# A change to a kernel

A Trainium2 kernel in raw Bass. Each change is traced through the code before it is run; then its result is given, and at the end why.

## The kernel

This version passes the check below. Parts that the changes do not touch are left out, as marked.

~~~python
from contextlib import ExitStack, contextmanager
import numpy as np
import concourse.bass as bass
import concourse.mybir as mybir
F32 = mybir.dt.float32
F32R = mybir.dt.float32r
BF16 = mybir.dt.bfloat16
I32 = mybir.dt.int32
U32 = mybir.dt.uint32
ALU = mybir.AluOpType
ACT = mybir.ActivationFunctionType
AX = mybir.AxisListType
P = 128
BATCH, SEQ, EMB = 4, 512, 256
TOKENS = BATCH * SEQ
TILES = TOKENS // P
ROWS = SEQ // P
KC = EMB // P
EXPERTS, TOPK = 32, 4
SLOT_TILES = 96
SLOTS = SLOT_TILES * P
USED_TILES = (TOKENS * TOPK + EXPERTS * (P - 1)) // P
UNROLL = 4
STEPS = 8
# ... lines 25 to 30 stand in the diff
GROUPS1 = 4
MASKED = -1e30
PARTS_AT, W_PARTS_AT = 1024, 2 * KC * SEQ
# ... lines 34 to 40 stand in the diff
    for n, w in _CONST.items():
        if n == name:
# ... lines 43 to 48 left out
def make_buffers(nc, ctx):
    s = Buffers()
    def sb(name, shape, dt=F32):
        t = ctx.enter_context(nc.sbuf_tensor(name, shape, dt))
        return t
    s.const = sb("const", [P, CONST_W])
    s.identb = sb("identb", [P, P], BF16)
    s.maskb = sb("maskb", [P, P], BF16)
# ... lines 57 to 63 stand in the diff
    big_a_at = nc.sbuf_base
    s.big_a = sb("big_a", [P, 80 * 256])
    s.parts = nc.alloc_sbuf_tensor_at("parts", [P, PARTS_W], F32R, offset=big_a_at + 4 * PARTS_AT)
    s.parts1 = nc.alloc_sbuf_tensor_at("parts1", [P, 8 * SEQ], F32R, offset=big_a_at + 4 * 2 * SEQ)
    s.big_b = sb("big_b", [P, 32 * 256])
    probs_at = nc.sbuf_base
    s.probs = sb("probs", [P, 2, 1280])
# ... lines 71 to 75 left out
    s.wq = sb("wq", [P, 2, KC, P])
# ... lines 77 to 79 left out
    s.kh = sb("kh", [P, TILES, 2 * H0])
    s.weight = sb("weight", [P, TILES, TOPK])
# ... lines 82 to 87 stand in the diff
    s.rsum = sb("rsum", [P, 2, ROWS])
    s.stats = sb("stats", [P, TILES, 6])
    s.meanvar = sb("meanvar", [P, TILES, 2])
    s.rstd = sb("rstd", [P, TILES])
    s.ps = [ctx.enter_context(nc.psum_tensor(f"bank{i}", [P, 512], F32)) for i in range(8)]
# ... lines 93 to 105 left out
    s.gath = [s.big_a[:, at:at + UNROLL * EMB].rearrange("p (j e) -> p j e", j=UNROLL) for at in (0, 64 * 256)]
    return s
@contextmanager
def signals(nc, tag):
    made = []
    def sem(name):
        made.append(nc.alloc_semaphore(name=f"{name}_{tag}"))
        return made[-1]
# ... lines 114 to 116 left out
class Link:
    def __init__(self, eng, sem):
        self.eng, self.sem, self.n = eng, sem, 0
    def __call__(self, ins):
        self.n += 1
        ins.then_inc(self.sem, 1)
        self.eng.wait_ge(self.sem, self.n)
# ... lines 124 to 133 stand in the diff
        x_ins = [x_in] + [sem(f"x_in0_{i}") for i in range(1, 4)]
        block = ctx.enter_context(nc.Block())
        @block.sync
        def _(sp):
            xv = d["x"].rearrange("(t p) e -> p t e", p=P)
            sp.dma_start(s.x[:, 0:4], xv[:, 0:4]).then_inc(x_ins[0], 16)
            small = const_at("cos0")[0]
            sp.dma_start(s.const[:, 0:small], d["const"][:, 0:small]).then_inc(const_in, 16)
            for c in range(1, 4):
                sp.dma_start(s.x[:, 4 * c:4 * c + 4], xv[:, 4 * c:4 * c + 4]).then_inc(x_ins[c], 16)
            sp.dma_start(wcat, d["wcat0"].rearrange("(k p) n -> p k n", p=P)).then_inc(w_in, 16)
# ... lines 145 to 155 stand in the diff
        @block.vector
        def _(dve):
            def statistics(c):
# ... lines 159 to 161 left out
                for t in range(4 * c, 4 * c + 4):
                    dve.wait_ge(stat, t + 1)
                    nc.vector.bn_aggr(s.meanvar[:, t, :], s.stats[:, t, :]).then_inc(aggr, 1)
                dve.wait_ge(aggr, 4 * c + 4)
                nc.vector.tensor_scalar(s.rstd[:, 4 * c:4 * c + 4], s.meanvar[:, 4 * c:4 * c + 4, 1], 1e-5, None,
                                        ALU.add).then_inc(var_ready, 1)
            def normalise(c):
                dve.wait_ge(std_ready, c + 1)
                rstd = s.rstd[:, 4 * c:4 * c + 4]
# ... lines 171 to 177 stand in the diff
                statistics(c)
                normalise(c - 1)
            dve.wait_ge(const_in, 16)
            nc.vector.tensor_copy(s.identb[:], s.c("ident")).then_inc(cast, 1)
            nc.vector.tensor_copy(s.maskb[:], s.c("mask")).then_inc(cast, 1)
            nc.vector.tensor_copy(s.beforeb[:], s.c("before")).then_inc(cast, 1)
            nc.vector.tensor_copy(s.onesb[:], s.c("ones")).then_inc(cast, 1)
# ... lines 185 to 192 left out
        def _(act):
            for c in range(4):
                act.wait_ge(var_ready, c + 1)
                rstd = s.rstd[:, 4 * c:4 * c + 4]
                nc.scalar.activation(rstd, rstd, ACT.Sqrt).then_inc(std_ready, 1)
            for g in range(TILES // 4 * KC):
                act.wait_ge(turned, g + 1)
                nc.scalar.activation(s.xnT[:, g % KC, g // KC * 512:(g // KC + 1) * 512], s.ps[g % 4][:, :],
                                     ACT.Copy).then_inc(xnT_ready, 1)
            for g in range(TILES // 2):
                act.wait_ge(proj_done, 2 * g + 2)
                src = s.ps[4 + g % 4][:, 0:2 * PROJ0].rearrange("p (t n) -> p t n", t=2)
                nc.scalar.activation(s.vp[:, 2 * g:2 * g + 2, :], src[:, :, PV0:PV0 + D0], ACT.Copy).then_inc(vp_out, 1)
        @block.tensor
        def _(pe):
# ... lines 208 to 235 left out
GAIN_AT, PROJ_AT, ROUTE_AT = 0, 4096, 5120
# ... lines 237 to 240 left out
    at = TAIL1
# ... lines 242 to 248 left out
    at = 0
# ... lines 250 to 253 left out
    nw, gate, sg, su, sd = views
# ... lines 255 to 258 left out
    at = b % 2 * 4 * SEQ
    return [s.parts1[:, at + i * SEQ:at + (i + 1) * SEQ] for i in range(4)]
def route_block(nc, s, d, layer, xs_zeroed=None):
    n = TILES * EXPERTS
    at = ROUTE_AT
# ... lines 264 to 272 left out
    picked = [te(scratch()) for _ in range(TOPK)]
# ... lines 274 to 276 left out
    top, arg, argf = tk(scratch(TILES * 8)), tk(scratch(TILES * 8).bitcast(U32)), tk(scratch(TILES * 8))
    slot_f, shifted_top = scratch(TOPK * TILES), tk(scratch(TOPK * TILES))
# ... lines 279 to 281 left out
    tile_col = scratch(1)
    assert at <= 48 * 256
    def over_experts(a):
        return a.unsqueeze(2).to_broadcast([P, TILES, EXPERTS])
# ... lines 286 to 292 stand in the diff
        proj, gate = kg[:, :, 0:2 * H0], kg[:, :, 2 * H0:4 * H0]
        mag, logf, soft, cum = (te(s.big_a[:, GAIN_AT + i * ng:GAIN_AT + (i + 1) * ng]) for i in range(4))
        khT = s.probs[0:H0, :, :].rearrange("p a n -> p (a n)")[:, 0:TOKENS]
# ... lines 296 to 298 left out
    else:
        _, _, sg, su, sd = shared_weights(s)
# ... lines 301 to 308 left out
    with signals(nc, f"r{layer}") as sem, ExitStack() as ctx:
        row_read = sem("row_read")
        dlink, top_ready, weights_exp, many_ready, counted, ranked = map(
            sem, ("dlink", "top", "weights_exp", "many", "counted", "ranked"))
        ntile_ready, ends_done, col_ready, row_done, slots_done = map(sem, ("ntile", "ends", "col", "row", "slots"))
        logf_ready, soft_ready, summed, exp_ready, gained, kh_ready, kh_turned, khT_ready, kh_out = map(
            sem, ("logf", "soft", "summed", "expcum", "gained", "kh", "kh_turned", "khT", "kh_out"))
        alink, kp_done, kp_out, kp_ready = map(sem, ("alink", "kp_done", "kp_out", "kp_ready"))
        projected, taken, gated, silu_done, hid_ready, down_done, x_added = map(
            sem, ("projected", "taken", "gated", "silu", "hid", "down", "x_added"))
# ... lines 319 to 324 stand in the diff
            def _(sp):
                gu, dn = d["gu1"].rearrange("(k p) n -> p k n", p=P), d["dn1"]
                sp.dma_start(s.dn1[:, EARLY_DN1:], dn[:, EARLY_DN1:]).then_inc(early_in, 16)
                sp.dma_start(s.gu1[:, 1, EARLY_GU1:], gu[:, 1, EARLY_GU1:]).then_inc(early_in, 16)
                for b in range(BATCH):
                    q_hi, q_lo, k_hi, k_lo = (a.bitcast(F32) for a in parts1(s, b))
                    stack = d["stack1"][b]
                    sp.wait_ge(high_ready, 2 * b + 2)
                    sp.dma_start(stack[0, :, 0], q_hi).then_inc(stored[b % 2], 16)
                    sp.dma_start(stack[2, :, 0], q_hi).then_inc(stored[b % 2], 16)
                    sp.dma_start(stack[0, :, 1], k_hi).then_inc(stored[b % 2], 16)
                    sp.dma_start(stack[1, :, 1], k_hi).then_inc(stored[b % 2], 16)
                    sp.wait_ge(low_ready, 2 * b + 2)
                    sp.dma_start(stack[1, :, 0], q_lo).then_inc(stored[b % 2], 16)
                    sp.dma_start(stack[2, :, 1], k_lo).then_inc(stored[b % 2], 16)
                for i in range(2):
                    sp.wait_ge(stored[i], 16 * 6 * BATCH // 2)
                sp.wait_ge(early_in, 32)
        if layer == 0:
            @block.sync
            def _(sp):
# ... lines 346 to 352 stand in the diff
                h = D0 // 2
# ... lines 354 to 362 left out
            else:
                def split_low(b):
# ... lines 365 to 368 left out
                    nc.gpsimd.tensor_tensor(q_lo, q_full, q_hi.bitcast(F32), ALU.subtract).then_inc(low_ready, 1)
# ... lines 370 to 375 stand in the diff
                    split_low(b)
                for k in range(TOPK):
                    pool.wait_ge(moved[k], 16 * EARLY_TILES)
        @block.scalar
        def _(act):
# ... lines 381 to 400 left out
            else:
                def split_high(b):
                    q_hi, _, k_hi, _ = parts1(s, b)
# ... lines 404 to 419 left out
        def _(pe):
# ... lines 421 to 431 left out
            def ends():
                pe.wait_ge(ntile_ready, 1)
                nc.tensor.matmul(ENDS[:, :], ntile, s.c("before")[0:EXPERTS, 0:2 * EXPERTS],
# ... lines 435 to 441 stand in the diff
                    return a.rearrange("p (b i h) -> p b i h", b=BATCH, i=ROWS)
# ... lines 443 to 447 left out
                        mm = nc.tensor.matmul(SUMS[step][:, at + j * w:at + ROWS * w], s.c("ones"),
                                              flat[:, at:at + (ROWS - j) * w], start=False,
                                              stop=b == BATCH - 1 and j == ROWS - 1)
                mm.then_inc(summed, 1)
# ... lines 452 to 468 left out
                        mm = nc.tensor.transpose(s.ps[4 + c][0:H0, i * P:(i + 1) * P], s.kh[:, 4 * c + i, 0:H0], s.c("ident"))
# ... lines 470 to 517 left out
        def _(dve):
# ... lines 519 to 559 left out
            for k in range(TOPK):
                ins = v.tensor_tensor(onehot[k], over_tiles(s.c("iota")), over_experts(argf[:, :, k]), ALU.is_equal)
                if k % 2:
                    link(ins)
                    ins = v.tensor_tensor(pair[k // 2], onehot[k - 1], onehot[k], ALU.add)
# ... lines 565 to 570 stand in the diff
            if layer == 1:
                take(0)
# ... lines 573 to 589 left out
            link(v.tensor_scalar(ended, ENDS[:, 1:EXPERTS + 1], s.c("index"), None, ALU.is_le))
# ... lines 591 to 604 left out
            link(ins)
            slots = slot_f.rearrange("p (k t) -> p k t", k=TOPK)
# ... lines 607 to 616 stand in the diff
                hidden(b - 1)
                take(b)
# ... lines 619 to 624 stand in the diff
        nc.gpsimd.indirect_dma_start(
            out=d["xs"], out_offset=bass.IndirectOffsetOnAxis(ap=slot[:, k, t:t + 1], axis=0),
            in_=s.xn[:, t, :], in_offset=None, bounds_check=SLOTS - 1, oob_is_err=False,
        ).then_inc(scattered[k], 16)
ROW_AT = [0, P, 3 * P, 6 * P]
# ... lines 630 to 642 left out
QUERY_TERMS = [(k, wp, xp) for k in range(KC) for wp, xp in ((0, 0), (0, 1), (1, 0))]
LAST_BANKS = (5, 3, 4, 0)
def attention_block0(nc, s, d, rows, extra):
# ... lines 646 to 664 left out
    with signals(nc, f"a{rows[0]}") as sem, ExitStack() as ctx:
# ... lines 666 to 668 left out
        turned, out_a, weighted, o_ready = map(sem, ("turned", "outa", "weighted", "o_ready"))
        wout_done, x_added = map(sem, ("wout_done", "x_added"))
        w_in = [sem(f"wq_in{i}") for i in range(2)]
        kh_in = [sem(f"kh_in{i}") for i in range(2)]
        gathered = [sem(f"gathered{i}") for i in range(UNROLL)]
        gu_in, stat, aggr = map(sem, ("gu_in", "stat", "aggr"))
        block = ctx.enter_context(nc.Block())
        @block.sync
        def _(sp):
            wq = d["wq0"].rearrange("(h k p) n -> p h k n", k=KC, p=P)
            for u in range(NU):
                bi, h, par = u // H0, u % H0, u % 2
                if u >= 2:
                    sp.wait_ge(wlow, u - 1)
                sp.dma_start(s.wq[:, par], wq[:, h]).then_inc(w_in[par], 16)
                if u >= 2:
                    sp.wait_ge(k_ready, u - 1)
                b = rows[bi]
                sp.dma_start(s.khb[:, par], d["khT"][h:h + 1, b * SEQ:(b + 1) * SEQ].to_broadcast([P, SEQ])
                             ).then_inc(kh_in[par], 16)
            if extra == "scatter":
                sp.wait_ge(q_done, NU)
                sp.wait_ge(wout_done, ROWS * (len(rows) - 1))
                sp.dma_start(s.gu0, d["gu0"].rearrange("(k p) n -> p k n", p=P)).then_inc(gu_in, 16)
                sp.wait_ge(gu_in, 16)
# ... lines 694 to 911 left out
        def _(act):
# ... lines 913 to 932 left out
            def outs(u):
# ... lines 934 to 936 left out
                for j in TURN_ORDER:
# ... lines 938 to 940 left out
                    nc.scalar.activation(s.probsT[:, COL_AT[j]:COL_AT[j] + w], s.ps[bank][:, at:at + w], ACT.Copy,
                                         scale=s.kh[:, rows[bi] * ROWS + j, H0 + h:H0 + h + 1]).then_inc(out_a, 1)
# ... lines 943 to 962 left out
def expert_block(nc, s, d, layer):
# ... lines 964 to 970 stand in the diff
                       for i in range(3))
# ... lines 972 to 1001 stand in the diff
            def read_expert(i):
                pe.reg_load(expert[i % (LAG + 3)], s.tile_expert[0:1, i:i + 1])
            def expert_of(i):
                return pe.snap(expert[i % (LAG + 3)], min_val=0, max_val=EXPERTS - 1)
            def turn_rows(i, k):
                if k == 0:
                    pe.wait_ge(x_in[i % UNROLL], 16 * (i // UNROLL + 1))
# ... lines 1009 to 1027 left out
                nc.tensor.transpose(s.ps[4 + i % 2][0:inter, 0:P], hid[:, i % 2, :], s.c("ident")).then_inc(hid_turned, 1)
# ... lines 1029 to 1055 left out
        def _(act):
            def gate(i):
                act.wait_ge(gu_done, i + 1)
                if i >= 2:
                    act.wait_ge(hid_ready, i - 1)
                nc.scalar.activation(silu[:, i % 2, :], s.ps[2 + i % 2][:, 0:inter], ACT.Silu).then_inc(silu_done, 1)
            def out(i):
                j = i % UNROLL
# ... lines 1064 to 1079 stand in the diff
            def rowsT_out(i):
                dve.wait_ge(turned, i + 1)
                if i >= 2:
                    dve.wait_ge(gu_done, i - 1)
                v.tensor_copy(rowsT[:, i % 2, :], s.ps[i % 2][:, 0:EMB]).then_inc(rowsT_ready, 1)
            def hidden(i):
                dve.wait_ge(silu_done, i + 1)
                if i >= 2:
                    dve.wait_ge(hid_turned, i - 1)
                v.tensor_tensor(hid[:, i % 2, :], silu[:, i % 2, :], s.ps[2 + i % 2][:, inter:W], ALU.mult).then_inc(hid_ready, 1)
            def hidT_out(i):
                dve.wait_ge(hid_turned, i + 1)
# ... lines 1092 to 1104 stand in the diff
    return [a.rearrange("p (i n) -> p i n", i=ROWS) for a in (s.qT[:, 0], s.qT[:, 1], s.kT[:, 0], s.kT[:, 1])]
def norm_block1(nc, s, d):
    xn1 = s.big_a[:, 0:TILES * EMB].rearrange("p (t e) -> p t e", t=TILES)
    xfT = s.big_b[:, 0:KC * TOKENS].rearrange("p (k n) -> p k n", k=KC)
    nw, gate, sg, su, sd = shared_weights(s)
    rms = s.kh[:, 0, 0:TILES]
# ... lines 1111 to 1113 left out
    with signals(nc, "n1") as sem, ExitStack() as ctx:
        w_in, attn_in, var_ready, std_ready, rstd_ready, xn_ready = map(
            sem, ("w_in", "attn_in", "var", "std", "rstd", "xn"))
# ... lines 1117 to 1120 left out
        block = ctx.enter_context(nc.Block())
        @block.sync
        def _(sp):
            def kchunks(a):
                return a.rearrange("(k p) n -> p k n", p=P)
            def load(name, src, k=None):
                dst = attn1_view(s, name)
                sp.dma_start(dst if k is None else dst.rearrange("p (k n) -> p k n", k=k), src).then_inc(attn_in, 16)
# ... lines 1129 to 1145 left out
        def _(pool):
            add = nc.gpsimd.tensor_tensor
            link = Link(pool, plink)
            pool.wait_ge(attn_in, 16 * 10)
            link(add(wqs, raw_q[:, :, 0], raw_q[:, :, 1], ALU.add))
            link(add(wqs, wqs, raw_q[:, :, 2], ALU.add))
            link(add(wqs, wqs, raw_q[:, :, 3], ALU.add))
            link(add(bqs, bq[:, 0:1], bq[:, 1:2], ALU.add))
            link(add(bqs, bqs, bq[:, 2:3], ALU.add))
            link(add(bqs, bqs, bq[:, 3:4], ALU.add))
            for c in range(4):
                pool.wait_ge(xn_ready, 4 * c + 4)
                tiles = slice(4 * c, 4 * c + 4)
                link(add(s.x[:, tiles], s.x[:, tiles], xn1[:, tiles], ALU.add))
        @block.vector
        def _(dve):
# ... lines 1162 to 1165 left out
            v.reciprocal(s.rstd[:], s.rstd[:]).then_inc(rstd_ready, 1)
# ... lines 1167 to 1169 left out
            v.tensor_scalar(rms, rms, 1e-6, None, ALU.add).then_inc(ms_ready, 1)
            for t in range(TILES):
                v.tensor_scalar(xn1[:, t, :], s.x[:, t, :], s.meanvar[:, t, 0:1], s.rstd[:, t:t + 1],
                                ALU.subtract, ALU.mult).then_inc(xn_ready, 1)
            dve.wait_ge(rms_std, 1)
            v.reciprocal(rms, rms).then_inc(rms_ready, 1)
            dve.wait_ge(rms_ready, 1)
# ... lines 1177 to 1183 stand in the diff
        @block.scalar
        def _(act):
            a = nc.scalar.activation
            act.wait_ge(var_ready, 1)
            a(s.rstd[:], s.rstd[:], ACT.Sqrt).then_inc(std_ready, 1)
            act.wait_ge(ms_ready, 1)
            a(rms, rms, ACT.Sqrt).then_inc(rms_std, 1)
            for dst, turned, out in ((s.xnT, turned_n, xnT_ready), (xfT, turned_f, xfT_ready)):
                for g in range(TILES // 4 * KC):
                    act.wait_ge(turned, g + 1)
                    a(dst[:, g % KC, g // KC * 512:(g // KC + 1) * 512], s.ps[g % 4][:, :], ACT.Copy).then_inc(out, 1)
        @block.tensor
        def _(pe):
            def logits(c):
# ... lines 1198 to 1221 left out
def attention_block1(nc, s, d):
# ... lines 1223 to 1232 left out
    with signals(nc, "c") as sem, ExitStack() as ctx:
        scored, maxed, shift_ready, producted, score_ready, exped = map(
            sem, ("scored", "maxed", "shift", "producted", "score", "exped"))
        weighted, head_out, summed, recip_ready, normed, wo_done, x_added = map(
# ... lines 1237 to 1243 stand in the diff
            gu, dn = d["gu1"].rearrange("(k p) n -> p k n", p=P), d["dn1"]
            def load_stack(u):
                b, h = divmod(u, H1)
                for part in range(3):
                    sp.dma_start(s.stacks[part * HP1:(part + 1) * HP1, u % STACKS1].bitcast(F32),
                                 d["stack1"][b, part, h * HP1:(h + 1) * HP1].rearrange("l a n -> l (a n)")
                                 ).then_inc(stack_in[u % STACKS1], 16)
# ... lines 1251 to 1256 stand in the diff
                    z = a + EARLY_GU1 // 8
                    sp.dma_start(s.gu1[:, :, a:z], gu[:, :, a:z]).then_inc(w_in, 16)
                    sp.dma_start(s.gu1[:, 0, EARLY_GU1 + a:EARLY_GU1 + z], gu[:, 0, EARLY_GU1 + a:EARLY_GU1 + z]
                                 ).then_inc(w_in, 16)
                elif u < 12:
                    a = (u - 8) * EARLY_DN1 // 4
                    z = a + EARLY_DN1 // 4
                    sp.dma_start(s.dn1[:, a:z], dn[:, a:z]).then_inc(w_in, 16)
                if u + STACKS1 < NU:
                    sp.wait_ge(producted, u + 1)
                    load_stack(u + STACKS1)
# ... lines 1268 to 1273 stand in the diff
                for t, k in late[len(late) * u // NU:len(late) * (u + 1) // NU]:
                    scatter_tile(nc, s, d, 1, t, moved, (k,))
            for k in range(TOPK):
                pool.wait_ge(moved[k], 16 * (TILES - EARLY_TILES))
        @block.tensor
        def _(pe):
# ... lines 1280 to 1282 left out
            def mask(bank, at, w, stop, transposed):
# ... lines 1284 to 1394 left out
            v.tensor_copy(s.onesr[:], s.c("ones")).then_inc(ones_ready, 1)
# ... lines 1396 to 1403 left out
        def _(act):
            def exps(u):
                for n, (bank, tiles) in enumerate(SCORES1_T):
                    at, w = PROBS1_AT[n], sum(ROWS - j for j, _ in tiles) * P
                    act.wait_ge(score_ready, len(SCORES1_T) * u + n + 1)
                    if n == 0 and u >= 2:
                        act.wait_ge(weighted, u - 1)
                    nc.scalar.activation(probsT[u % 2][:, at:at + w], s.ps[bank][:, 0:w], ACT.Exp).then_inc(exped, 1)
            def head_of(u):
                b, h = divmod(u, H1)
                lanes = slice(h * HP1, (h + 1) * HP1)
                act.wait_ge(weighted, u + 1)
                if b >= 2 and h == 0:
                    act.wait_ge(wo_done, 2 * (b - 1))
                nc.scalar.activation(heads[b % 2][lanes], HEAD_BANK[lanes, :], ACT.Copy).then_inc(head_out, 1)
            for u in range(NU):
                exps(u)
# ... lines 1421 to 1457 stand in the diff
MAXED1 = {0: 1, 1: 3, 2: 4}
# ... lines 1459 to 1462 left out
def constants():
    i = np.arange(P)
    c = np.zeros((P, CONST_W), np.float32)
    def put(name, v):
        a, b = const_at(name)
        c[:, a:b] = v
    put("ident", np.eye(P))
    put("before", i[:, None] < i[None, :])
    put("upto", i[:, None] <= i[None, :])
    put("ones", 1.0)
# ... lines 1473 to 1478 stand in the diff
    put("cos0", np.tile(np.cos(ang), (2, 1)))
    put("sin0", np.concatenate([np.sin(ang), -np.sin(ang)]))
# ... lines 1481 to 1485 left out
    return c, np.concatenate(rotate1, axis=1).astype(np.float32)
def layout(inputs):
    w = {k: np.asarray(v) for k, v in inputs.items()}
# ... lines 1489 to 1494 stand in the diff
    out["wout0"] = w["L0_attn_Wout"].T
    out["gu0"] = w["L0_ffn_gate_up_proj"].transpose(1, 0, 2).reshape(EMB, EXPERTS * 2 * I0)
# ... lines 1497 to 1499 left out
    def spread(a, parts):
        picked = a[..., np.concatenate(parts)]
        return picked.reshape(*picked.shape[:-2], -1)
    wq = w["L1_attn_Wq"].reshape(EMB, H1, GROUPS1, D1).transpose(0, 2, 1, 3)
# ... lines 1504 to 1526 left out
def program(nc, d):
    with ExitStack() as ctx:
        s = make_buffers(nc, ctx)
        with signals(nc, "xs") as sem:
            xs_zeroed = sem("xs_zeroed")
# ... lines 1532 to 1541 left out
def kernel(**inputs):
    import concourse.bacc as bacc
    from concourse.bass_utils import run_bass_kernel_spmd
    arrays = layout(inputs)
# ... lines 1546 to 1552 stand in the diff
    result = run_bass_kernel_spmd(nc, [{f"in_{name}": a for name, a in arrays.items()}], core_ids=[0])
    return result.results[0]["out"].reshape(BATCH, SEQ, EMB)
~~~

## The check

Each version is built for the chip and then run in the instruction-level simulator with its race detector on. The run must end, and the outputs must be finite and agree with the reference within bounds. A version can fail by a data race, a semaphore race, a deadlock, NaN or inf, wrong values, a read of memory that it has not written, or a refusal by the build. The simulator fills memory that was never written with NaN and refuses most reads of bytes that still belong to an earlier tile.

## Change 1, to the kernel above

~~~diff
--- before.py
+++ after.py
@@ -25,6 +25,13 @@
 EARLY_TILES = 6
 CAP1 = 2 * TOKENS * TOPK // EXPERTS
 OUT_OF_RANGE = 1 << 16
+XW = EMB + 2 * TOPK
+EXPERT_AT, DEST_AT = EMB, EMB + TOPK
+TRASH = UNROLL * P
+PLACES = 8
+ZEROS = 16
+ZERO_W = SLOT_TILES * XW // ZEROS
+LAST_ROW_TILE = CAP1 // P - 1
 H0, D0, I0 = 16, 128, 96
 H1, D1, I1 = 4, 16, 128
 HP1 = 32
@@ -34,7 +41,7 @@
 PARTS_W = W_PARTS_AT + 2 * 2 * KC * P
 PV0, PKH0, PG0, PGATE0 = 0, D0, D0 + 2 * H0, D0 + 4 * H0
 PROJ0 = PGATE0 + EXPERTS
-_CONST = dict(ident=P, before=P, upto=P, ones=P, mask=P, iota=EXPERTS, index=1,
+_CONST = dict(ident=P, before=P, upto=P, ones=P, mask=P, iota=EXPERTS, index=1, trash=UNROLL,
               cos0=SEQ, sin0=SEQ)
 def const_at(name):
     at = 0
@@ -57,7 +64,7 @@
     s.beforeb = sb("beforeb", [P, P], BF16)
     s.onesb = sb("onesb", [P, P], BF16)
     s.x = sb("x_res", [P, TILES, EMB])
-    s.xn = sb("xn", [P, TILES, EMB])
+    s.xn = sb("xn", [P, TILES, XW])
     xnT_at = nc.sbuf_base
     s.xnT = sb("xnT", [P, KC, TOKENS])
     s.xlow = nc.alloc_sbuf_tensor_at("xlow", [P, KC, TOKENS], F32R, offset=xnT_at)
@@ -82,6 +89,10 @@
     s.slot_w = sb("slot_w", [P, TOPK, TILES], I32)
     s.slot_r = sb("slot_r", [P, TOPK, TILES], I32)
     s.tile_expert = sb("tile_expert", [1, SLOT_TILES], I32)
+    s.tile_tag = sb("tile_tag", [P, SLOT_TILES])
+    s.place = sb("place", [P, PLACES], I32)
+    s.place_f = sb("place_f", [P, UNROLL])
+    s.last_tile = sb("last_tile", [P, 1], I32)
     s.logits = sb("logits", [P, TILES, EXPERTS])
     s.negmax = sb("negmax", [P, 2, ROWS])
     s.psumrow = sb("sumrow", [P, 2, ROWS])
@@ -124,10 +135,10 @@
 def norm_block0(nc, s, d, xs_zeroed):
     wcat = s.big_a[:, 0:KC * PROJ0].rearrange("p (k n) -> p k n", k=KC)
     wk = key_weights(s)
-    zeros = s.big_a[:, 48 * 256:56 * 256]
+    zeros = s.big_a[:, 48 * 256:48 * 256 + ZERO_W]
     kg = s.big_a[:, 4096:4096 + TILES * 4 * H0].rearrange("p (t n) -> p t n", t=TILES)
     with signals(nc, "n0") as sem, ExitStack() as ctx:
-        const_in, x_in, w_in, zero_made = map(sem, ("const_in", "x_in0", "w_in0", "zero_made"))
+        const_in, x_in, w_in, dest_in, zero_made = map(sem, ("const_in", "x_in0", "w_in0", "dest_in", "zero_made"))
         cast, stat, aggr, var_ready, std_ready, rstd_ready, xn_ready = map(
             sem, ("cast", "stat0", "aggr0", "var0", "std0", "rstd0", "xn0"))
         turned, xnT_ready, proj_done, vp_out, kg_out = map(sem, ("turned0", "xnT0", "proj0", "vp_out", "kg_out"))
@@ -145,11 +156,13 @@
             sp.dma_start(s.const[:, small:], d["const"][:, small:]).then_inc(w_in, 16)
             sp.dma_start(wk, d["wk0"].rearrange("(k p) n -> p k n", p=P)).then_inc(w_in, 16)
             sp.dma_start(s.wout, d["wout0"].rearrange("(h p) n -> p h n", p=P)).then_inc(w_in, 16)
+            sp.dma_start(s.xn[:, :, DEST_AT:XW], d["dest"].rearrange("p (t k) -> p t k", t=TILES)).then_inc(dest_in, 16)
             sp.wait_ge(zero_made, 1)
             xs = d["xs"].rearrange("(p r) e -> p (r e)", p=P)
-            for c in range(12):
-                sp.dma_start(xs[:, 2048 * c:2048 * (c + 1)], zeros).then_inc(xs_zeroed, 16)
+            for c in range(ZEROS):
+                sp.dma_start(xs[:, ZERO_W * c:ZERO_W * (c + 1)], zeros).then_inc(xs_zeroed, 16)
             sp.wait_ge(w_in, 16 * 4)
+            sp.wait_ge(dest_in, 16)
         @block.gpsimd
         def _(pool):
             nc.gpsimd.memset(zeros, 0.0).then_inc(zero_made, 1)
@@ -171,7 +184,7 @@
                 nc.vector.reciprocal(rstd, rstd).then_inc(rstd_ready, 1)
                 dve.wait_ge(rstd_ready, c + 1)
                 for t in range(4 * c, 4 * c + 4):
-                    nc.vector.tensor_scalar(s.xn[:, t, :], s.x[:, t, :], s.meanvar[:, t, 0:1], s.rstd[:, t:t + 1],
+                    nc.vector.tensor_scalar(s.xn[:, t, 0:EMB], s.x[:, t, :], s.meanvar[:, t, 0:1], s.rstd[:, t:t + 1],
                                             ALU.subtract, ALU.mult).then_inc(xn_ready, 1)
             statistics(0)
             for c in range(1, 4):
@@ -286,7 +299,7 @@
     def over_tiles(a):
         return a.unsqueeze(1).to_broadcast([P, TILES, EXPERTS])
     RANK, small = s.ps[0], s.ps[1]
-    COUNT, ENDS, TILE_ROW = small[0:EXPERTS, 0:P], small[:, P:P + 2 * EXPERTS], small[0:1, 2 * P:2 * P + SLOT_TILES]
+    COUNT, ENDS, TILE_ROW = small[0:EXPERTS, 0:P], small[:, P:P + 2 * EXPERTS], small[:, 2 * P:2 * P + SLOT_TILES]
     if layer == 0:
         ng = TILES * 2 * H0
         kg = s.big_a[:, PROJ_AT:PROJ_AT + TILES * 4 * H0].rearrange("p (t n) -> p t n", t=TILES)
@@ -319,6 +332,7 @@
         moved = [sem(f"moved{k}") for k in range(TOPK)]
         rotated, high_ready, low_ready, early_in = map(sem, ("rotated", "high", "low", "early_in"))
         stored = [sem(f"stored{i}") for i in range(2)]
+        tagged, place_found = sem("tagged"), sem("place_found")
         block = ctx.enter_context(nc.Block())
         if layer == 1:
             @block.sync
@@ -346,7 +360,7 @@
                 sp.wait_ge(khT_ready, 4)
                 sp.dma_start(d["khT"], khT).then_inc(kh_out, 16)
                 sp.wait_ge(kh_out, 16)
-                sp.wait_ge(xs_zeroed, 16 * 12)
+                sp.wait_ge(xs_zeroed, 16 * ZEROS)
         @block.gpsimd
         def _(pool):
             if layer == 0:
@@ -370,6 +384,7 @@
                     nc.gpsimd.tensor_tensor(k_lo, k_full, k_hi.bitcast(F32), ALU.subtract).then_inc(low_ready, 1)
                 split_low(0)
                 pool.wait_ge(slots_done, 1)
+                pool.wait_ge(tagged, 1)
                 for b in range(1, BATCH):
                     for t in (2 * b - 2, 2 * b - 1):
                         scatter_tile(nc, s, d, 1, t, moved)
@@ -435,7 +450,8 @@
                                  start=True, stop=True).then_inc(ends_done, 1)
             def tile_row():
                 pe.wait_ge(col_ready, 1)
-                nc.tensor.matmul(TILE_ROW[:, :], tile_col[0:SLOT_TILES, :], s.c("ident")[0:SLOT_TILES, 0:SLOT_TILES],
+                nc.tensor.matmul(TILE_ROW[:, :], tile_col[0:SLOT_TILES, :].to_broadcast([SLOT_TILES, P]),
+                                 s.c("ident")[0:SLOT_TILES, 0:SLOT_TILES],
                                  start=True, stop=True).then_inc(row_done, 1)
             def running_sum(step, tri):
                 def by_row(a):
@@ -565,6 +581,8 @@
                     if k == TOPK - 1:
                         link(ins)
             v.tensor_tensor(many, pair[0], pair[1], ALU.add).then_inc(many_ready, 1)
+            v.tensor_scalar(s.xn[:, :, EXPERT_AT:DEST_AT], argf[:, :, 0:TOPK], float(1 + EXPERTS * layer), None,
+                            ALU.add).then_inc(tagged, 1)
             if layer == 0:
                 dve.wait_ge(exp_ready, 1)
                 v.tensor_tensor(logf, proj, cum, ALU.mult).then_inc(gained, 1)
@@ -607,10 +625,21 @@
             if layer == 0:
                 link(v.tensor_copy(s.slot_r[:], slots))
             else:
-                link(v.tensor_copy(s.slot_w[:], slots))
-                v.tensor_scalar(s.slot_r[:], s.slot_w[:], OUT_OF_RANGE - 1, None, ALU.bitwise_and).then_inc(slots_done, 1)
+                v.tensor_copy(s.slot_w[:], slots).then_inc(slots_done, 1)
+                kept = kept_weight(s)
+                v.scalar_tensor_tensor(out=kept[:], in0=slot_f.rearrange("p (k t) -> p t k", k=TOPK),
+                                       scalar=float(OUT_OF_RANGE), in1=s.weight[:], op0=ALU.is_lt, op1=ALU.mult)
+                offset_of = picked[0].rearrange("p t e -> p (t e)")[0:EXPERTS, 0:EXPERTS]
+                v.scalar_tensor_tensor(out=offset_of, in0=ENDS[0:EXPERTS, 0:EXPERTS], scalar=0.0,
+                                       in1=s.c("ident")[0:EXPERTS, 0:EXPERTS], op0=ALU.add, op1=ALU.mult,
+                                       accum_out=s.place_f[0:EXPERTS, 0:1]).then_inc(place_found, 1)
+                dve.wait_ge(place_found, 1)
+                v.tensor_scalar(s.last_tile[0:EXPERTS, :], s.place_f[0:EXPERTS, 0:1], float(LAST_ROW_TILE),
+                                float(USED_TILES - 1), ALU.add, ALU.min)
             dve.wait_ge(row_done, 1)
-            v.tensor_copy(s.tile_expert[:], TILE_ROW[:, :]).then_inc(row_read, 1)
+            if layer == 1:
+                link(v.tensor_scalar(s.tile_tag[:], TILE_ROW[:, :], float(1 + EXPERTS), None, ALU.add))
+            v.tensor_copy(s.tile_expert[:], TILE_ROW[0:1, :]).then_inc(row_read, 1)
             if layer == 0:
                 return
             for b in range(1, BATCH):
@@ -619,6 +648,11 @@
                 add_down(b - 1)
             hidden(BATCH - 1)
             add_down(BATCH - 1)
+def kept_weight(s):
+    return s.slot_r.bitcast(F32).rearrange("p k t -> p (k t)").rearrange("p (t k) -> p t k", k=TOPK)
+def route_scratch(s, i):
+    at = ROUTE_AT + i * TILES * EXPERTS
+    return s.big_a[:, at:at + TILES * EXPERTS].rearrange("p (t e) -> p t e", t=TILES)
 def scatter_tile(nc, s, d, layer, t, scattered, choices=range(TOPK)):
     slot = s.slot_r if layer == 0 else s.slot_w
     for k in choices:
@@ -964,7 +998,7 @@
     inter = I0 if layer == 0 else I1
     gu, dn = (s.gu0, s.dn0) if layer == 0 else (s.gu1, s.dn1)
     W = 2 * inter
-    rows_in = s.probs[:].rearrange("p a n -> p (a n)")[:, 0:UNROLL * EMB].rearrange("p (j e) -> p j e", j=UNROLL)
+    rows_in = s.probs[:].rearrange("p a n -> p (a n)")[:, 0:UNROLL * XW].rearrange("p (j e) -> p j e", j=UNROLL)
     rowsT = s.probsT[:, 0:2 * EMB].rearrange("p (j n) -> p j n", j=2)
     outs = s.rope.rearrange("p a (b e) -> p (a b) e", e=EMB)
     silu, hid, hidT = (s.khb.rearrange("p a n -> p (a n)")[:, 2 * P * i:2 * P * (i + 1)].rearrange("p (j n) -> p j n", j=2)
@@ -972,30 +1006,62 @@
     silu, hid = silu[:, :, 0:inter], hid[:, :, 0:inter]
     LAG, DOWN_CHUNKS = (8, 8) if layer == 0 else (2, 0)
     if layer == 0:
-        at = UNROLL * EMB
+        at = UNROLL * XW
         hidT = s.probs[:].rearrange("p a n -> p (a n)")[:, at:at + (LAG + 2) * P].rearrange("p (j n) -> p j n", j=LAG + 2)
     HELD = LAG + 2 if layer == 0 else 2
+    LAST_LAG, IN_FLIGHT = 7, 3
+    matched = s.wq[:].rearrange("p a k n -> p (a k n)")[:, 0:2 * TOPK].rearrange("p (j k) -> p j k", j=2)
     with signals(nc, f"e{layer}") as sem, ExitStack() as ctx:
         turned, rowsT_ready, gu_done, silu_done, hid_ready, hid_turned, hidT_ready, down_done, out_ready = map(
             sem, ("turned", "rowsT", "gu_done", "silu", "hid", "hid_turned", "hidT", "down", "out"))
         w_in = sem("w_in")
         x_in = [sem(f"x_in{j}") for j in range(UNROLL)]
         y_out = [sem(f"y_out{j}") for j in range(UNROLL)]
+        last_out = [sem(f"last_out{j}") for j in range(UNROLL)]
+        met, placed = sem("met"), sem("placed")
         block = ctx.enter_context(nc.Block())
         N = USED_TILES
         @block.sync
         def _(sp):
+            def last_row(i):
+                sp.wait_ge(out_ready, i + 1)
+                sp.dma_start(d["last"][i:i + 1, :], outs[P - 1:P, i % UNROLL]).then_inc(last_out[i % UNROLL], 16)
             for i in range(N):
                 if i >= UNROLL:
                     sp.wait_ge(turned, i - UNROLL + 1)
+                    if layer == 1:
+                        sp.wait_ge(met, i - UNROLL + 1)
                 sp.dma_start(rows_in[:, i % UNROLL], d["xs"][i * P:(i + 1) * P, :]).then_inc(x_in[i % UNROLL], 16)
                 if UNROLL - 1 <= i < UNROLL - 1 + DOWN_CHUNKS // 2:
                     for c in range(2):
                         w = EXPERTS * EMB // DOWN_CHUNKS
                         at = (2 * (i - UNROLL + 1) + c) * w
                         sp.dma_start(dn[:, at:at + w], d["dn0"][:, at:at + w]).then_inc(w_in, 16)
+                if layer == 1 and i >= LAST_LAG:
+                    last_row(i - LAST_LAG)
+            if layer == 1:
+                for i in range(N - LAST_LAG, N):
+                    last_row(i)
+                for j in range(UNROLL):
+                    sp.wait_ge(last_out[j], 16 * len(range(j, N, UNROLL)))
             if DOWN_CHUNKS:
                 sp.wait_ge(w_in, 16 * DOWN_CHUNKS)
+        if layer == 1:
+            @block.gpsimd
+            def _(pool):
+                for i in range(N):
+                    j = i % UNROLL
+                    pool.wait_ge(placed, i + 1)
+                    pool.wait_ge(out_ready, i + 1)
+                    if i >= IN_FLIGHT:
+                        ago = i - IN_FLIGHT
+                        pool.wait_ge(y_out[ago % UNROLL], 16 * (ago // UNROLL + 1))
+                    nc.gpsimd.indirect_dma_start(
+                        out=d["yk"], out_offset=bass.IndirectOffsetOnAxis(ap=s.place[:, i % PLACES:i % PLACES + 1], axis=0),
+                        in_=outs[:, j], in_offset=None,
+                    ).then_inc(y_out[j], 16)
+                for j in range(UNROLL):
+                    pool.wait_ge(y_out[j], 16 * len(range(j, N, UNROLL)))
         @block.tensor
         def _(pe):
             expert = [pe.alloc_register(f"expert{j}_e{layer}") for j in range(LAG + 3)]
@@ -1064,16 +1130,20 @@
                 act.wait_ge(down_done, i + 1)
                 if i >= UNROLL:
                     act.wait_ge(y_out[j], 16 * (i // UNROLL))
+                    if layer == 1:
+                        act.wait_ge(last_out[j], 16 * (i // UNROLL))
                 nc.scalar.activation(outs[:, j], s.ps[6 + i % 2][:, 0:EMB], ACT.Copy).then_inc(out_ready, 1)
-                act.wait_ge(out_ready, i + 1)
-                act.dma_start(d["ys"][i * P:(i + 1) * P, :], outs[:, j]).then_inc(y_out[j], 16)
+                if layer == 0:
+                    act.wait_ge(out_ready, i + 1)
+                    act.dma_start(d["ys"][i * P:(i + 1) * P, :], outs[:, j]).then_inc(y_out[j], 16)
             for i in range(N + LAG):
                 if i < N:
                     gate(i)
                 if i >= LAG:
                     out(i - LAG)
-            for j in range(UNROLL):
-                act.wait_ge(y_out[j], 16 * len(range(j, N, UNROLL)))
+            if layer == 0:
+                for j in range(UNROLL):
+                    act.wait_ge(y_out[j], 16 * len(range(j, N, UNROLL)))
         @block.vector
         def _(dve):
             v = nc.vector
@@ -1092,13 +1162,37 @@
                 if i >= HELD:
                     dve.wait_ge(down_done, i - HELD + 1)
                 v.tensor_copy(hidT[0:inter, i % HELD, :], s.ps[4 + i % 2][0:inter, 0:P]).then_inc(hidT_ready, 1)
+            def meet(i):
+                row = rows_in[:, i % UNROLL]
+                dve.wait_ge(x_in[i % UNROLL], 16 * (i // UNROLL + 1))
+                if i >= UNROLL:
+                    dve.wait_ge(placed, i - UNROLL + 1)
+                v.scalar_tensor_tensor(out=matched[:, i % 2], in0=row[:, EXPERT_AT:DEST_AT], scalar=s.tile_tag[:, i:i + 1],
+                                       in1=row[:, DEST_AT:XW], op0=ALU.is_equal, op1=ALU.mult,
+                                       accum_out=s.place_f[:, i % UNROLL:i % UNROLL + 1]).then_inc(met, 1)
+            def place(i):
+                if i >= PLACES:
+                    ago = i - PLACES
+                    dve.wait_ge(y_out[ago % UNROLL], 16 * (ago // UNROLL + 1))
+                dve.wait_ge(met, i + 1)
+                v.tensor_tensor(s.place[:, i % PLACES:i % PLACES + 1], s.place_f[:, i % UNROLL:i % UNROLL + 1],
+                                s.c("trash")[:, i % UNROLL:i % UNROLL + 1], ALU.max).then_inc(placed, 1)
+            if layer == 1:
+                for i in range(2):
+                    meet(i)
             for i in range(2):
                 rowsT_out(i)
+                if layer == 1:
+                    place(i)
             for i in range(N + 2):
                 if i < N:
                     hidden(i)
+                if layer == 1 and i + 2 < N:
+                    meet(i + 2)
                 if i + 2 < N:
                     rowsT_out(i + 2)
+                    if layer == 1:
+                        place(i + 2)
                 if 1 <= i < N + 1:
                     hidT_out(i - 1)
 def values1(s):
@@ -1177,7 +1271,7 @@
             dve.wait_ge(w_in, 16 * 5)
             for t in range(TILES):
                 dve.wait_ge(xn_ready, t + 1)
-                v.scalar_tensor_tensor(out=s.xn[:, t, :], in0=xn1[:, t, :], scalar=rms[:, t:t + 1], in1=nw,
+                v.scalar_tensor_tensor(out=s.xn[:, t, 0:EMB], in0=xn1[:, t, :], scalar=rms[:, t:t + 1], in1=nw,
                                        op0=ALU.mult, op1=ALU.mult).then_inc(xf_ready, 1)
             dve.wait_ge(logits_done, 1)
             v.tensor_copy(s.logits[:], s.ps[7][:, :].rearrange("p (t e) -> p t e", t=TILES)).then_inc(logits_out, 1)
@@ -1237,7 +1331,7 @@
             sem, ("weighted", "head_out", "summed", "recip", "normed", "wo_done", "x_added"))
         stack_in = [sem(f"stack_in{i}") for i in range(STACKS1)]
         moved = [sem(f"moved{i}") for i in range(TOPK)]
-        w_in, sums_in, ones_ready = sem("w_in"), sem("sums_in"), sem("ones_ready")
+        w_in, sums_in, ones_ready, dropped = sem("w_in"), sem("sums_in"), sem("ones_ready"), sem("dropped")
         block = ctx.enter_context(nc.Block())
         @block.sync
         def _(sp):
@@ -1251,6 +1345,7 @@
             for u in range(STACKS1):
                 load_stack(u)
             sp.dma_start(sums, d["sums1"]).then_inc(sums_in, 16)
+            sp.wait_ge(dropped, 2 * TOPK)
             for u in range(NU):
                 if u < 8:
                     a = u * EARLY_GU1 // 8
@@ -1268,6 +1363,14 @@
             sp.wait_ge(w_in, 16 * 20)
         @block.gpsimd
         def _(pool):
+            link = Link(pool, dropped)
+            full, part = route_scratch(s, 9), route_scratch(s, TOPK)
+            for k in range(TOPK):
+                w = s.weight[:, :, k].unsqueeze(2).to_broadcast([P, TILES, EXPERTS])
+                link(nc.gpsimd.tensor_tensor(part if k else s.logits[:], route_scratch(s, k), w, ALU.mult))
+                if k:
+                    link(nc.gpsimd.tensor_tensor(s.logits[:], s.logits[:], part, ALU.add))
+            link(nc.gpsimd.tensor_tensor(s.logits[:], s.logits[:], full, ALU.mult))
             late = [(t, k) for t in range(EARLY_TILES, TILES) for k in range(TOPK)]
             for u in range(NU):
                 pool.wait_ge(shift_ready, u + 1)
@@ -1421,37 +1524,95 @@
                 if u:
                     head_of(u - 1)
             head_of(NU - 1)
+DIAGONAL = (2, 3)
+LAST_SUM_BANKS = (4, 5, 6, 7, 0, 1, 2, 3)
 def combine_block1(nc, s, d):
-    gath = s.big_a[:, 0:TILES * TOPK * EMB].rearrange("p (j e) -> p j e", j=TILES * TOPK)
+    planes = s.big_a[:, 0:TILES * TOPK * EMB].rearrange("p (k t e) -> p k t e", k=TOPK, t=TILES)
+    last = s.big_b[0:EXPERTS, 0:EMB]
+    droppedT = s.big_b[0:EXPERTS, EMB:EMB + TOKENS]
+    at = EMB + TOKENS
+    diag = s.big_b[:, at:at + len(DIAGONAL) * TOKENS].rearrange("p (k t n) -> p k t n", k=len(DIAGONAL), t=TILES)
+    weight = kept_weight(s)
+    direct = [k for k in range(TOPK) if k not in DIAGONAL]
+    PAIRS = TILES // 2
     with signals(nc, "m") as sem, ExitStack() as ctx:
-        x_added, y_stored = sem("x_added"), sem("y_stored")
-        gathered = [sem(f"gathered{t}") for t in range(TILES)]
+        x_added, y_stored, last_in, diag_ready, turned, droppedT_ready, summed = map(
+            sem, ("x_added", "y_stored", "last_in", "diag", "turned", "droppedT", "summed"))
+        plane_in = [sem(f"plane_in{g}") for g in range(PAIRS)]
         block = ctx.enter_context(nc.Block())
+        yk = d["yk"][TRASH:, :].rearrange("(k t p) e -> p k t e", k=TOPK, t=TILES)
+        ADDS = 2 * len(direct) + 1
+        def load(eng, g, k):
+            eng.dma_start(planes[:, k, 2 * g:2 * g + 2], yk[:, k, 2 * g:2 * g + 2]).then_inc(plane_in[g], 16)
         @block.sync
         def _(sp):
             out = d["out"].rearrange("(t p) e -> p t e", p=P)
-            for g in range(TILES // 2):
-                sp.wait_ge(x_added, 2 * TOPK * (g + 1))
+            for g in range(PAIRS):
+                for k in direct:
+                    load(sp, g, k)
+            for g in range(PAIRS):
+                sp.wait_ge(x_added, ADDS * (g + 1))
                 sp.dma_start(out[:, 2 * g:2 * g + 2], s.x[:, 2 * g:2 * g + 2]).then_inc(y_stored, 16)
-            sp.wait_ge(y_stored, 16 * TILES // 2)
+            sp.wait_ge(y_stored, 16 * PAIRS)
         @block.gpsimd
         def _(pool):
-            for t in range(TILES):
-                for k in range(TOPK):
-                    nc.gpsimd.indirect_dma_start(
-                        out=gath[:, t * TOPK + k], out_offset=None, in_=d["ys"],
-                        in_offset=bass.IndirectOffsetOnAxis(ap=s.slot_r[:, k, t:t + 1], axis=0),
-                    ).then_inc(gathered[t], 16)
+            nc.gpsimd.indirect_dma_start(
+                out=last, out_offset=None, in_=d["last"],
+                in_offset=bass.IndirectOffsetOnAxis(ap=s.last_tile[0:EXPERTS, :], axis=0)).then_inc(last_in, 16)
+        @block.scalar
+        def _(act):
+            a = nc.scalar.activation
+            def diagonals(g):
+                for t in (2 * g, 2 * g + 1):
+                    for n, k in enumerate(DIAGONAL):
+                        a(diag[:, n, t], s.c("ident"), ACT.Copy, scale=weight[:, t, k:k + 1]).then_inc(diag_ready, 1)
+            for g in range(PAIRS):
+                for k in DIAGONAL:
+                    load(act, g, k)
+            diagonals(0)
+            for c in range(4):
+                act.wait_ge(turned, c + 1)
+                a(droppedT[:, c * 4 * P:(c + 1) * 4 * P], s.ps[c][0:EXPERTS, :], ACT.Copy,
+                  scale=1.0 / OUT_OF_RANGE).then_inc(droppedT_ready, 1)
+            for g in range(1, PAIRS):
+                diagonals(g)
+        @block.tensor
+        def _(pe):
+            for c in range(4):
+                for i in range(4):
+                    mm = nc.tensor.transpose(s.ps[c][0:EXPERTS, i * P:(i + 1) * P], s.logits[:, 4 * c + i, :], s.c("ident"))
+                mm.then_inc(turned, 1)
+            for g in range(PAIRS):
+                bank = LAST_SUM_BANKS[g]
+                if bank < 4:
+                    pe.wait_ge(droppedT_ready, bank + 1)
+                pe.wait_ge(plane_in[g], 16 * TOPK)
+                pe.wait_ge(diag_ready, 2 * len(DIAGONAL) * (g + 1))
+                for i in range(2):
+                    t, at = 2 * g + i, i * EMB
+                    for n, k in enumerate(DIAGONAL):
+                        nc.tensor.matmul(s.ps[bank][:, at:at + EMB], diag[:, n, t], planes[:, k, t], start=n == 0, stop=False)
+                    if i == 0:
+                        pe.wait_ge(last_in, 16)
+                        pe.wait_ge(droppedT_ready, g // 2 + 1)
+                    mm = nc.tensor.matmul(s.ps[bank][:, at:at + EMB], droppedT[:, t * P:(t + 1) * P], last, start=False, stop=True)
+                mm.then_inc(summed, 1)
         @block.vector
         def _(dve):
-            for t in range(TILES):
-                dve.wait_ge(gathered[t], 16 * TOPK)
-                for k in range(TOPK):
-                    if k:
-                        dve.wait_ge(x_added, TOPK * t + k)
-                    nc.vector.scalar_tensor_tensor(out=s.x[:, t, :], in0=gath[:, t * TOPK + k],
-                                                   scalar=s.weight[:, t, k:k + 1], in1=s.x[:, t, :],
-                                                   op0=ALU.mult, op1=ALU.add).then_inc(x_added, 1)
+            v = nc.vector
+            for g in range(PAIRS):
+                dve.wait_ge(plane_in[g], 16 * TOPK)
+                for n, k in enumerate(direct):
+                    for i in range(2):
+                        t = 2 * g + i
+                        if n:
+                            dve.wait_ge(x_added, ADDS * g + 2 * (n - 1) + i + 1)
+                        v.scalar_tensor_tensor(out=s.x[:, t, :], in0=planes[:, k, t], scalar=weight[:, t, k:k + 1],
+                                               in1=s.x[:, t, :], op0=ALU.mult, op1=ALU.add).then_inc(x_added, 1)
+                dve.wait_ge(summed, g + 1)
+                dve.wait_ge(x_added, ADDS * g + 2 * len(direct))
+                v.tensor_tensor(s.x[:, 2 * g:2 * g + 2, :], s.x[:, 2 * g:2 * g + 2, :],
+                                s.ps[LAST_SUM_BANKS[g]][:, :].rearrange("p (t e) -> p t e", t=2), ALU.add).then_inc(x_added, 1)
 STACKS1 = 4
 SCORES1 = ((0, ((3, 0),)), (1, ((2, 0), (0, 384))), (2, ((1, 0),)))
 MAXIMA1 = ((3, 0, 0), (2, 1, 0), (0, 1, 384), (1, 2, 0))
@@ -1473,6 +1634,7 @@
     put("mask", np.where(i[None, :] > i[:, None], MASKED, 0.0))
     put("iota", np.arange(EXPERTS)[None, :])
     put("index", i[:, None])
+    put("trash", i[:, None] + P * np.arange(UNROLL)[None, :])
     pos = np.arange(SEQ, dtype=np.float32)
     inv = (np.float32(10000.0) ** (-np.arange(0, D0, 2, dtype=np.float32) / D0)).astype(np.float32)
     ang = inv[:, None] * pos[None, :]
@@ -1489,6 +1651,9 @@
     const, rotate1 = constants()
     out = {"const": const, "rotate1": rotate1, "x": w["L0_attn_x"].reshape(TOKENS, EMB)}
     kvT = w["L0_attn_Wkv"].T
+    token = np.arange(TOKENS).reshape(TILES, P)
+    dest = TRASH + token.T[:, :, None] + TOKENS * np.arange(TOPK)[None, None, :]
+    out["dest"] = dest.reshape(P, TILES * TOPK).astype(np.float32)
     out["wcat0"] = np.concatenate([kvT[:, D0:], w["L0_attn_Wkvh"].T, w["L0_attn_Wg"].T, w["L0_ffn_gate"]], axis=1)
     out["wk0"] = kvT[:, 0:D0]
     out["wq0"] = w["L0_attn_Wq"].T.reshape(KC, P, H0, D0).transpose(2, 0, 1, 3).reshape(H0 * KC * P, D0)
@@ -1546,7 +1711,8 @@
     nc = bacc.Bacc("TRN2", target_bir_lowering=False, num_devices=1)
     d = {name: nc.dram_tensor(f"in_{name}", a.shape, mybir.dt.float32, kind="ExternalInput").ap()
          for name, a in arrays.items()}
-    for name, shape in dict(khT=(H0, TOKENS), stack1=(BATCH, 3, P, 2, SEQ), xs=(SLOTS, EMB), ys=(USED_TILES * P, EMB)).items():
+    for name, shape in dict(khT=(H0, TOKENS), stack1=(BATCH, 3, P, 2, SEQ), xs=(SLOTS, XW), ys=(USED_TILES * P, EMB),
+                             yk=(TRASH + TOPK * TOKENS, EMB), last=(USED_TILES, EMB)).items():
         d[name] = nc.dram_tensor(f"{name}_dram", shape, mybir.dt.float32).ap()
     d["out"] = nc.dram_tensor("out", (TOKENS, EMB), mybir.dt.float32, kind="ExternalOutput").ap()
     program(nc, d)
~~~

### Trace

1. Inventory.
- Constants: XW = 264, EXPERT_AT 256, DEST_AT 260, TRASH 512, ZERO_W = 96*264/16 = 1584. `trash` joins the const table. `xn` widens. `tile_tag`, `place`, `place_f`, `last_tile` are new.
- norm_block0: narrower zeros, `dest` load, semaphore `dest_in`, normalise writes only 0:EMB.
- route_block: TILE_ROW covers 128 partitions of bank 1, `tagged` and `place_found` appear, slot_r becomes the kept weight, ENDS gets a late read, `last_tile` and `tile_tag` are written.
- expert_block: rows of 264, `meet`/`place` on DVE, Pool scatter to `yk`, `last_row` on SP, `last_out`, `met`, `placed`.
- norm_block1: narrower xn write. attention_block1: Pool work under `dropped`.
- combine_block1: rewritten with planes, diagonals and PSUM sums. Layout gives `dest`; DRAM gains `yk` and `last`.

2. Zeros. The xs view has 96*264 = 25344 columns per partition, and 16 chunks of 1584 cover it. The source is big_a 12288 to 13872, inside the former 12288 to 14336. `sp.wait_ge(xs_zeroed, 16 * ZEROS)` matches sixteen DMAs.

3. Is `dest` in place before scattering? SP waits for `dest_in` at 16 inside the n0 block. The printed later writers touch 0:EMB or 256:260, so columns 260:264 survive in the printed lines. Values reach 512+2047+6144 = 8703, exact in fp32.

4. Tags. Layer 0 writes 1..32, layer 1 writes 33..64, and padding is 0. `tile_tag` adds 33 to the tile's expert, so stale layer 0 rows and zero rows miss. Pool waits for `tagged` before the early scatters; in layer 0 the printed scatter is in a later block.

5. The wider tile row. lhsT is [96,128] by broadcast, rhs is [96,96], and the output is [128,96], at columns 256 to 352 of bank 1. It fits in the bank, and start=True clears bits, not data, so the finished ENDS data remains.

6. Does the late ENDS read meet the tile_row write? PE waits only on `col_ready`. DVE reads `ENDS[0:EXPERTS, 0:EXPERTS]` before `dve.wait_ge(row_done, 1)`. Both use bank 1, quadrant 0, at disjoint columns. The Trainium skill's PSUM page says different columns of one bank and quadrant still collide if accessed at once. No printed wait orders this pair. Several DVE operations appear to stand between col_ready and the read, but the deciding lines 591 to 604 are left out. A possible bank conflict stays open.

7. The kept weight needs its shapes written out.
`kept_weight` returns slot_r viewed as `"p (t k) -> p t k"` with k=4, which is [128,16,4]. `in1=s.weight[:]` is [P, TILES, TOPK] = [128,16,4]. The other input is `slot_f.rearrange("p (k t) -> p k t", k=TOPK)`, which is [128,4,16].
Could slot_f itself be stored t-major? `slots = slot_f.rearrange("p (k t) -> p k t", k=TOPK)` is copied to slot_w [P, TOPK, TILES], so storage is k-major and in0 really has k outside.
So one instruction gets inputs 4x16 and 16x4. Streamed flat, element 1 would pair slot (k=0,t=1) with weight (t=0,k=1), and element 17 would pair slot (k=1,t=1) with weight (t=4,k=1). Both have 64 elements per partition, but the dimension sizes do not agree. An elementwise operation by shape has no valid pairing here and no broadcast, since 4 against 16 is neither equal nor 1. Some other printed elementwise calls bring PSUM operands into the output's shape by `rearrange`. The Trainium skill does not say whether the builder compares shapes.

8. What if it were streamed flat? The mask slot_f < 65536 would land on the wrong (t,k) entries. With no assignment beyond CAP1 = 512 the mask is all ones and the result is right. With some beyond, a kept assignment loses its weight and a dropped one keeps its own.
A dropped assignment is not scattered either, since its slot is out of range, so its `yk` row has no printed writer. `load` would still read it, and zero times NaN is NaN. So the flat reading is harmless only if no expert passes 512, against a mean of 256. The inputs are not printed.

9. last_tile. The diagonal of ENDS sums to the expert's first tile, plus 3, capped at 94. `place_found` orders the accumulator read. `last` has 95 rows and `last_row` writes all of them.

10. Expert buffers. rows_in takes 1056 floats and hidT 10*128 = 1280, together 2336 of 2560. SP reloads slot i%4 only after `turned` and `met` reach i-3, so both readers are finished.

11. meet and place. Trip 0: meet(0) waits x_in[0] at 16, place(0) waits met 1. Trip 4: meet(4) waits placed 1. Trip 8: place(8) waits y_out[0] at 16. Trip 94: place(94) waits y_out[86%4=2] at 16*22, for tile 86. The matched half i%2 is rewritten after place(i-2) has waited for that meet.

12. Deadlock on the last rows? out(m) waits last_row(m-4), issued on SP trip m+3, which needs turned and met at m, that is tile m-1. PE turns m-1 ahead of down(m), as rowsT of m is needed first. Its earlier last_row waits are for older outputs. At the end SP drains tiles 88 to 94. No cycle appears in the printed code.

13. Pool scatter. With i >= 3 it waits for tile i-3, so the same y_out[j] never has two DMAs in flight. Indices in one DMA are unique: tokens differ, and trash rows are 128*j+p. Trash rows reused by tile i+4 follow the completion of tile i.

14. `dropped`: one link for k=0, two each for k=1..3, one final, so 8, equal to `2 * TOPK`. The identity of route_scratch 0..3 and 9 rests on lines left out.

15. Combine. ADDS = 2*2+1 = 5. The second pair waits x_added 5g+i+1, the final add waits 5g+4, and SP waits 5(g+1). Each plane_in[g] gets four DMAs, so 64. Banks 4..7 are free first; banks 0..3 wait on their droppedT copy. The i=1 half starts with start=True after half 0 is complete, so clearing bits costs nothing. DVE waits `summed` before reading the bank.

16. Weighing. The definite defect is the 4x16 against 16x4 operand pair in the kept-weight instruction. It is met when the instruction is constructed or checked, before any runtime matter. The forecast is a refusal over mismatched operand shapes. Next come a pass if shapes are streamed flat and no assignment is dropped, wrong values if some are, and the bank 1 overlap.

Verdict before the run: the build refuses it (chance of passing: 27 in 100).

### Result

The version failed with a data race.

~~~text
PsumBankConflict: PSUM bank conflict (core 0): DVE READ(bank1) and the earlier PE WRITE(bank1) both use PSUM bank 1, partitions 0-31, and nothing orders them: the earlier instruction is PE instruction #2914 and engine DVE is only synchronized with PE instructions through #2909.
Prior Instruction I-14473 :  PE Matmult wait:S[col_r1]>=1 out=[dt.float32@bank1_set+256:[[512, 128], [1, 96]]] in=[dt.float32@const_set:[[1701, 96], [1, 96]], dt.float32@big_a_set+11344:[[20480, 96], [0, 128]]] start_tensor_calc=True stop_tensor_calc=True tile_size=(128, 128) tile_position=(0, 0)  update:S[row_r1]++1
Current Instruction I-14667 : DVE TensorScalarPtr out=[dt.float32@big_a_set+7168:[[20480, 32], [1, 32]], dt.float32@place_f_set:[[4, 32], [1, 1]]] in=[dt.float32@bank1_set+128:[[512, 32], [1, 32]], 0, dt.float32@const_set:[[1701, 32], [1, 32]]] op0=AluOpType.add reverse0=False op1=AluOpType.mult reverse1=False apply_transpose=False is_tensor_scalar_addr=False is_scalar_tensor_tensor=True is_tensor_tensor_scan=False negate_second_output=False  update:S[place_found_r1]++1
~~~

## Trying a fix

Step 6 found it: PE #2914, I-14473, is the `tile_row` matmul at bank1+256; DVE, synchronized only through PE #2909, reads bank1+128 in I-14667 on partitions 0-31. The `offset_of` read needs `row_done` before it; keeping the later wait also serves layer 0.

~~~diff
--- before.py
+++ after.py
@@ -631,4 +631,5 @@
                                        scalar=float(OUT_OF_RANGE), in1=s.weight[:], op0=ALU.is_lt, op1=ALU.mult)
                 offset_of = picked[0].rearrange("p t e -> p (t e)")[0:EXPERTS, 0:EXPERTS]
+                dve.wait_ge(row_done, 1)
                 v.scalar_tensor_tensor(out=offset_of, in0=ENDS[0:EXPERTS, 0:EXPERTS], scalar=0.0,
                                        in1=s.c("ident")[0:EXPERTS, 0:EXPERTS], op0=ALU.add, op1=ALU.mult,
~~~

`row_done` rises when the matmul completes, so the ENDS read follows it. PE needs only `col_ready` for that matmul in the printed lines, and DVE already waited there three instructions later, so no deadlock is expected. Step 7 misread the change: its rearrange yields `p t k`, matching the weight. A later fault in the unexecuted expert or combine blocks remains the main risk, most of it judged sound by the trace. Chance of passing: 85 in 100.

The patched version passed the check.

The run confirms that `dve.wait_ge(row_done, 1)` ahead of the `ENDS` read removes the conflict and causes no deadlock; the patched version was not run on a chip. The patch cures the fault. In layer 1 the later, kept wait adds no order; layer 0 still needs it. The rest of change 1 stands.

## Why change 1 failed

The deciding rule is that two engines must not use one PSUM bank and quadrant at once, even at disjoint columns. The check's message and the Trainium skill's PSUM page both bear it out. The DVE instructions between `col_ready` and the read take time but order nothing against PE's `tile_row` matmul.

The passing kernel already wrote `TILE_ROW` in quadrant 0 of bank 1. Its printed DVE read of it followed `row_done`, and this late `ENDS` read did not exist.

On a chip nothing orders the pair either. Where they overlap, the skill page gives `PSUM_COLLISION`, status 1004 and mostly wrong read data. Whether the timing overlaps there was not run.

The trace in hindsight. Step 6 found the exact pair and quadrant and said "No printed wait orders this pair", then left it open because DVE operations seemed to stand in between. Those operations cannot replace a wait on `row_done`, and that wait is printed below the read, so the step should have closed as a finding.

Step 7 is false. `slot_f.rearrange("p (k t) -> p t k", k=TOPK)` yields [128,16,4], not [128,4,16]: the right side of the pattern gives the output order. Its strides are t by 1 and k by 16, so it pairs each slot with its own `s.weight[:]` entry. The storage order was taken for the shape of the view.

Step 8's misplaced mask falls with it. Its other concern, `yk` rows of dropped assignments that no printed line writes, does not depend on step 7. The patched version keeps those lines and passed; whether any assignment was dropped is not printed.

Step 16 therefore ranked a refusal that does not exist above a conflict already traced.

To carry over. When a change adds an access to a PSUM bank and quadrant that another engine also uses, find the wait that orders one access after the other's completion, in either direction, even if the columns differ. Read a `rearrange` result's shape from the right side of its pattern.
